# A change to a kernel

A Trainium2 kernel in raw Bass. Each change is traced through the code before it is run; then its result is given, and at the end why.

## The inputs

From the reference program:

~~~python
kernel_name = 'mk_recurrent_d1_jaxref_r2_63b9a3'
_drawn_inputs = setup_inputs
def setup_inputs(seed: int=0):
    np.random.seed(seed)
    _w = jnp.asarray
    def _L0_attn_setup():
        import jax, jax.numpy as jnp
        import numpy as np
        import math
        B, L, D, N = (8, 2048, 512, 16)
        key = jax.random.key(seed)
        k1, k2, k3, k4, k5, k6 = jax.random.split(key, 6)
        return {'x': jax.random.normal(k1, (B, L, D), dtype=jnp.float32), 'delta': jax.random.normal(k2, (D, N, 1), dtype=jnp.float32), 'alpha': jax.random.normal(k3, (D, N, 1), dtype=jnp.float32), 'beta': jax.random.normal(k4, (D, N, 1), dtype=jnp.float32), 'gamma': jax.random.normal(k5, (D, N), dtype=jnp.float32), 'omega': jax.random.normal(k6, (D,), dtype=jnp.float32)}
    _L0_attn_in = _L0_attn_setup()
    def _L0_ffn_setup():
        import jax, jax.numpy as jnp
        import numpy as np
        D_MODEL = 512
        NUM_EXPERTS = 8
        TOP_K = 2
        key = jax.random.key(seed)
        ks = jax.random.split(key, 5)
        scale = 1.0 / np.sqrt(D_MODEL)
        x = jax.random.normal(ks[0], (4, 1024, D_MODEL), dtype=jnp.float32)
        We = jax.random.uniform(ks[1], (NUM_EXPERTS, D_MODEL, D_MODEL), jnp.float32, -scale, scale)
        be = jax.random.uniform(ks[2], (NUM_EXPERTS, D_MODEL), jnp.float32, -scale, scale)
        Wg = jax.random.uniform(ks[3], (NUM_EXPERTS, D_MODEL), jnp.float32, -scale, scale)
        bg = jax.random.uniform(ks[4], (NUM_EXPERTS,), jnp.float32, -scale, scale)
        return {'x': x, 'We': We, 'be': be, 'Wg': Wg, 'bg': bg}
    _L0_ffn_in = _L0_ffn_setup()
    _d = {'L0_attn_x': _L0_attn_in['x'], 'L0_attn_delta': _L0_attn_in['delta'], 'L0_attn_alpha': _L0_attn_in['alpha'], 'L0_attn_beta': _L0_attn_in['beta'], 'L0_attn_gamma': _L0_attn_in['gamma'], 'L0_attn_omega': _L0_attn_in['omega'], 'L0_ffn_We': _L0_ffn_in['We'], 'L0_ffn_be': _L0_ffn_in['be'], 'L0_ffn_Wg': _L0_ffn_in['Wg'], 'L0_ffn_bg': _L0_ffn_in['bg']}
    _x0 = _d['L0_attn_x']
    _d['L0_attn_x'] = jax.random.normal(jax.random.fold_in(jax.random.key(seed), 1), (2, 4096, 512), dtype=_x0.dtype)
    del _x0
    return _d
def setup_inputs(seed=0):
    import zlib
    import numpy as np
    out = dict(_drawn_inputs(seed))
    spreads = {}
    factors = {'L0_ffn_be': 4.592}
    for name, (base, spread) in spreads.items():
        noise = np.random.default_rng([zlib.crc32(name.encode()), seed]).standard_normal(out[name].shape)
        drawn = base * np.exp(spread * noise) if base else spread * noise
        out[name] = jnp.asarray(drawn.astype(out[name].dtype))
    for name, factor in factors.items():
        out[name] = (out[name] * factor).astype(out[name].dtype)
    return out
~~~

## The kernel

This version passes the check below. Parts that the changes do not touch are left out, as marked.

~~~python
import concourse.bass as bass
from concourse import mybir
from contextlib import ExitStack
P = 128
D = 512
NB = 2
NT = 64
TPB = NT // NB
NS = 16
GC = P // NS
NG = D // GC
NQ = 4
GPQ = NG // NQ
NE = 8
NPAIR = NE * (NE - 1) // 2
MIN_ROUNDS = NT // 4
MAX_ROUNDS = -(-((NT * P + NPAIR * (P - 1)) // P) // 4)
NX = 4 * MAX_ROUNDS + 4
TF = 8
XS = 1024.0
TAPS_AT = 5
EPS = 1e-5
C_ID, C_TRI, C_MASK, C_DESC, C_PAIR, C_DA, C_DB, C_ONE, C_E0, C_E1, C_IOTA = (
    0, 128, 256, 264, 272, 300, 328, 356, 357, 358, 359)
NCST = 360
def program(nc, x, delta, alpha, beta, gamma, omega, weT, be, wgT, bg, cst, tok, out):
    f32, i32, bf16, f16 = mybir.dt.float32, mybir.dt.int32, mybir.dt.bfloat16, mybir.dt.float16
    ALU, ACT, AX = mybir.AluOpType, mybir.ActivationFunctionType, mybir.AxisListType
    with ExitStack() as ctx:
        def sb(name, shape, dt=f32):
            return ctx.enter_context(nc.sbuf_tensor(name, shape, dt))
        def sem(name):
            return ctx.enter_context(nc.semaphore(name))
        kr = nc.dram_tensor("kr", [D, 2 * P], f32, kind="Internal").ap()
        s_dram = nc.dram_tensor("s_rows", [NT * P, D], f32, kind="Internal").ap()
        table = nc.dram_tensor("slot_table", [NX * P, TF], f32, kind="Internal").ap()
        x_rows = x.rearrange("b l d -> (b l) d")
        out_rows = out.rearrange("b l d -> (b l) d")
        XN = sb("XN", [P, NQ, NT, P])
        R = sb("R", [P, NG, P])
        Tb = sb("Tb", [P, 2, GC, P])
        Xg = sb("Xg", [P, 2, GC, NT])
        Rg = sb("Rg", [P, 4, P])
        V = sb("V", [P, 2, 2, P])
        rhs2 = sb("rhs2", [P, 2, GC, NT])
        SC = sb("SC", [P, 2, NB, TPB + 1])
        maskcq = sb("maskcq", [P, NG, GC])
        C = sb("C", [P, NCST])
        tri16 = sb("tri16", [P, P], bf16)
        ones16 = sb("ones16", [P, P], bf16)
        wg = sb("wg", [P, NQ, NE])
        bgs = sb("bgs", [P, NE])
        om8 = sb("om8", [GC, NG])
        wmax = sb("wmax", [P, 4 * NE])
        scl = sb("scl", [P, 4])
        small = sb("small", [P, 14, NG])
        PW, SG, QP = small[:, 0:4], small[:, 4:6], small[:, 6:14]
        SLF = small[:, 12]
        ra = small[:, 0:8]
        pr28 = small[:, 8:12].rearrange("p a b -> p (a b)")[:, 0:8 * NPAIR].rearrange("p (a r) -> p a r", r=NPAIR)
        RT = sb("RT", [P, NPAIR * NT])
        CNT = sb("CNT", [P, NPAIR, NT], bf16)
        RB = sb("RB", [P, 1344])
        TOK = sb("TOK", [P, NT, TF])
        SLOT = sb("SLOT", [P, NT], i32)
        AB = sb("AB", [P, 2])
        EO = sb("EO", [1, P], i32)
# ... lines 68 to 71 left out
        carrier = sb("carrier", [1, 1])
        xnb = [m[:, u].rearrange("p a b -> p (a b)") for u in range(2) for m in (rhs2, Xg)]
        xnT = [RT[:, u * D:(u + 1) * D] for u in range(2)]
        cmask = RT[:, 2 * D:3 * D].rearrange("p (g d) -> p g d", d=GC)
        LG = RT[:, 0:D].rearrange("p (t e) -> p t e", e=NE)
        LQ = RT[:, D:2 * D].rearrange("p (t e) -> p t e", e=NE)
        LR = RT[:, 2 * D:3 * D].rearrange("p (t e) -> p t e", e=NE)
        SCAN = RT[:, :].rearrange("p (r t) -> p r t", t=NT)
        tab0 = CNT[:, :, :].rearrange("p r t -> p (r t)")[:, 0:2 * NX * TF].bitcast(f32)
        kS = [RB[0:GC, u * D:(u + 1) * D].rearrange("p (g j) -> p g j", g=4) for u in range(2)]
        cmg = RT[:, 3 * D:3 * D + 8 * GC].rearrange("p (u g d) -> p u g d", u=2, d=GC)
        OH = RB[:, 0:NPAIR * NT // 2].bitcast(bf16).rearrange("p (t r) -> p t r", r=NPAIR)
        TMP = RB[:, NPAIR * NT // 2:NPAIR * NT // 2 + NPAIR * 16].rearrange("p (t r) -> p t r", r=NPAIR)
# ... lines 85 to 89 left out
        lgS = [CNTf[0:NE, D:D + 2 * P], RB[0:NE, 2 * D:2 * D + 2 * P]]
        W16 = XN[:, 0:2].rearrange("p q t d -> p (q t d)").bitcast(f16).rearrange(
            "p (e f c h) -> p e f c h", e=NE, f=2, c=NQ)
        def lanes(memory, *counts):
            at = [memory[:, i * D:(i + 1) * D] for i in range(sum(counts))]
            return [at[sum(counts[:k]):sum(counts[:k + 1])] for k in range(len(counts))]
        early = XN[:, 2].rearrange("p t d -> p (t d)")
        BE = early[:, 0:NE * D].rearrange("p (e h) -> p e h", e=NE)
        xg, xm, xmT = lanes(early[:, NE * D:], 4, 2, 2)
        xmT = [m.bitcast(f16).rearrange("p (f k) -> p f k", f=2) for m in xmT]
        sg, og = lanes(R[:, NG // 2:].rearrange("p g j -> p (g j)"), 4, 4)
        wch = [Rg[:, :, :].rearrange("p k j -> p (k j)"), CNTf[:, 0:D]]
        stage = R[:, 0:NQ * D // P].rearrange("p g j -> p (g j)").rearrange("p (c h) -> p c h", c=NQ)
        spread = RT[:, 3 * D + 64:3 * D + 64 + P]
        ba, bb = lanes(Tb[:, :, :, :].rearrange("p u c j -> p (u c j)"), 2, 2)
        tt, = lanes(Xg[:, :, :, :].rearrange("p u c t -> p (u c t)"), 2)
        gg, = lanes(rhs2[:, :, :, :].rearrange("p u c t -> p (u c t)"), 2)
        TB = RT[:, 0:NX * TF].rearrange("p (i f) -> p i f", f=TF)
        bank = [ctx.enter_context(nc.psum_tensor(f"bank{i}", [P, D], f32)) for i in range(8)]
        pLG = bank[6][:, :].rearrange("p (t e) -> p t e", e=NE)
        s_const, s_be, s_tab = sem("s_const"), sem("s_be"), sem("s_tab")
        sc_zero = sem("sc_zero")
        tk_ready = sem("tk_ready")
        kz_out = sem("kz_out")
        lg_ev, lg_done = sem("lg_ev"), sem("lg_done")
        w_in, w_free = [sem("w_in0"), sem("w_in1")], sem("w_free")
        wm_ready, wm_done, scl_ready = sem("wm_ready"), sem("wm_done"), sem("scl_ready")
        hi_ready, lo_ready, xhi_ready, xlo_ready = sem("hi_ready"), sem("lo_ready"), sem("xhi_ready"), sem("xlo_ready")
        st_in = [sem("st_in0"), sem("st_in1")]
        s_sig = sem("s_sig")
        z_ready = sem("z_ready")
        cm_ready, pk_done, ks_ev, ks_om = sem("cm_ready"), sem("pk_done"), sem("ks_ev"), sem("ks_om")
        ks_out = [sem("ks_out0"), sem("ks_out1")]
        x_in = [sem(f"x_in{k}") for k in range(4)]
        st_ready, sd_ready, xn_norm = sem("st_ready"), sem("sd_ready"), sem("xn_norm")
        xn_placed, xT_done, xT_ev, gate_done = sem("xn_placed"), sem("xT_done"), sem("xT_ev"), sem("gate_done")
        rg_ready, xg_ready, vt_done, v_ev = sem("rg_ready"), sem("xg_ready"), sem("vt_done"), sem("v_ev")
        s1_done, s_ext, rhs2_ready = sem("s1_done"), sem("s_ext"), sem("rhs2_ready")
        t_in = [sem("t_in0"), sem("t_in1")]
        t_done, s2_done, o_ev = sem("t_done"), sem("s2_done"), sem("o_ev")
        s_out = [sem(f"s_out{q}") for q in range(NQ)]
        lg_read, m_ready, e_ready, oh_ready = sem("lg_read"), sem("m_ready"), sem("e_ready"), sem("oh_ready")
# ... lines 132 to 138 left out
        t_ready, g_ready, o_ready = sem("t_ready"), sem("g_ready"), sem("o_ready")
        block = ctx.enter_context(nc.Block())
        def col(c, n=1):
            return C[:, c:c + n]
        def need(eng, semaphore, value):
            if not isinstance(value, int) or value > 0:
                eng.wait_ge(semaphore, value)
        def experts_of(eng, n):
            both = eng.value_load(EO[0:1, bass.ds(n, 1)], min_val=0, max_val=NE * NE - 1)
            return both // NE, both % NE
        def each_round(eng, body):
            last = eng.value_load(last_round[0:1, 0:1], min_val=MIN_ROUNDS - 1, max_val=MAX_ROUNDS - 1)
            looped(eng, 0, MIN_ROUNDS, body)
            with eng.Fori(MIN_ROUNDS, MAX_ROUNDS) as i:
                with eng.If(i <= last):
                    body(i)
            return last
        def looped(eng, lo, hi, body, peel=1):
            for i in range(lo, lo + peel):
                body(i)
            if hi > lo + peel:
                with eng.Fori(lo + peel, hi) as i:
                    body(i)
        @block.sync
        def _(sp):
            x_tiles = x_rows.rearrange("(t p) (q d) -> p t q d", p=P, q=NQ)
            def tiles(i):
                for k in range(4):
                    need(sp, x_in[k], i * 16)
                    sp.dma_start(XN[:, :, bass.ds(i * 4 + k, 1), :].rearrange("p q o d -> p q (o d)"),
                                 x_tiles[:, bass.ds(i * 4 + k, 1)].rearrange("p o q d -> p (o q) d")
                                 ).then_inc(x_in[k], 16)
            tiles(0)
            sp.dma_start(C[:], cst).then_inc(s_const, 16)
            for k, a in enumerate((delta, alpha, beta, gamma)):
                sp.dma_start(PW[:, k, :], a).then_inc(s_const, 16)
            sp.dma_start(om8[:], omega).then_inc(s_const, 16)
            sp.dma_start(wg[:], wgT).then_inc(s_const, 16)
# ... lines 177 to 185 left out
            def chunks(i):
                for u in range(2):
                    need(sp, w_free, i * 2 + (u - 1))
                    sp.dma_start(wch[u].rearrange("p (o h) -> p o h", o=1), we_rows[:, bass.ds(i * 2 + u, 1), :]
                                 ).then_inc(w_in[u], 16)
            def load(i):
                tiles(i)
                chunks(i - 1)
# ... lines 194 to 196 left out
            for u in range(2):
                sp.wait_ge(ks_out[u], 16 * 8)
            kr_t = bass.AP(kr.tensor, 0, [[1, P], [2 * P, D], [1, P]])
            def blocks(i):
                for r in range(2):
                    g = i * 2 + r
                    need(sp, t_done, g - 1)
                    sp.dma_start(Tb[:, r], kr_t[:, bass.ds(g * GC, GC), :]).then_inc(t_in[r], 16)
            s_view = s_dram.rearrange("(t p) d -> p t d", p=P)
            def store_s(q, j):
                sp.wait_ge(o_ev, GPQ * (q + 1))
                sp.dma_start(s_view[:, bass.ds(j * 8, 8), q * P:(q + 1) * P], XN[:, q, bass.ds(j * 8, 8), :]
                             ).then_inc(s_out[q], 16)
            looped(sp, 0, 8, blocks)
            def half_expert(e, r):
                need(sp, lo_ready, e * 4 + (2 * r - 2))
                sp.dma_start(stage[:, 2 * r:2 * r + 2], weT[:, 2 * r:2 * r + 2, bass.ds(e, 1), :]
                             .rearrange("p c o h -> p c (o h)")).then_inc(st_in[r], 16)
            def quarter(q, m, stored):
                for r in range(2):
                    blocks(m * 2 + (GPQ // 2 * q + r))
                    if q > 1 and not (isinstance(m, int) and q == 3 and m == 3 and r == 1):
                        half_expert(m + (4 * (q - 2) + r), 1 - r)
                    for j in stored[r]:
                        store_s(q - 1, j)
# ... lines 222 to 235 left out
        def _(pool):
            G_ = nc.gpsimd
            G_.memset(V[:], 0.0)
            G_.memset(tab0, 0.0)
            pool.drain()
            G_.memset(tab0.rearrange("p (i f) -> p i f", f=TF)[:, :, 0:2].bitcast(i32), NT * P).then_inc(z_ready, 1)
            G_.memset(R[:, :, P - 1:P], 1.0)
            pool.wait_ge(s_const, 16 * 9)
            pool.wait_ge(s_sig, 1)
            G_.tensor_copy(tri16[:], col(C_TRI, P))
            G_.tensor_tensor(PW[:, 0], SG[:, 0], SG[:, 1], ALU.mult)
            G_.tensor_tensor(PW[:, 1], SG[:, 0], PW[:, 2], ALU.mult)
            G_.tensor_scalar(PW[:, 3], PW[:, 3], NS ** -0.5, None, ALU.mult)
            pool.drain()
            G_.tensor_scalar(QP[:, 0], PW[:, 0], -1.0, 1.0, ALU.mult, ALU.add)
            G_.tensor_tensor(PW[:, 2], PW[:, 3], PW[:, 1], ALU.mult)
            pool.drain()
            G_.tensor_tensor(PW[:, 3], PW[:, 2], QP[:, 0], ALU.mult)
            for k in range(7):
                w = 1 << k
                G_.tensor_tensor(R[:, :, P - 2 * w:P - w], R[:, :, P - w:P],
                                 QP[:, k].unsqueeze(2).to_broadcast([P, NG, w]), ALU.mult)
                G_.tensor_tensor(QP[:, k + 1], QP[:, k], QP[:, k], ALU.mult)
                pool.drain()
            mask = col(C_MASK, GC).unsqueeze(1).to_broadcast([P, NG, GC])
            G_.tensor_tensor(cmask, mask, PW[:, 2].unsqueeze(2).to_broadcast([P, NG, GC]), ALU.mult)
            G_.tensor_tensor(maskcq[:], mask, PW[:, 3].unsqueeze(2).to_broadcast([P, NG, GC]), ALU.mult)
            pool.drain()
            def cm(u, j):
                G_.tensor_copy(cmg[:, u], cmask[:, bass.ds(j * 4, 4), :]).then_inc(cm_ready, 1)
            cm(0, 0)
            cm(1, 1)
            kr_g = kr.rearrange("(g d) j -> d g j", d=GC)
            def taps(i, last):
                for u in range(2):
                    pool.wait_ge(ks_ev, i * 2 + (u + 1))
                    G_.tensor_tensor(kS[u][:, :, P - 1:P], kS[u][:, :, P - 1:P],
                                     om8[:, bass.ds(i * 8 + 4 * u, 4)].unsqueeze(2), ALU.add).then_inc(ks_om, 1)
                    pool.wait_ge(ks_om, i * 2 + (u + 1))
                    G_.dma_start(kr_g[:, bass.ds(i * 8 + 4 * u, 4), 0:P], kS[u]).then_inc(ks_out[u], 16)
                    if not last:
                        cm(u, i * 2 + (2 + u))
            with pool.Fori(0, 7) as i:
                taps(i, False)
            taps(7, True)
            G_.memset(SC[:], 0.0)
            G_.memset(ones16[:], 1.0).then_inc(sc_zero, 1)
            def then_dma():
                nc.gpsimd.tensor_tensor(carrier[:], C[0:1, 0:1], C[0:1, 0:1], ALU.add)
            def scatter(i):
                for k in range(8):
                    t = i * 8 + k
                    nc.gpsimd.tensor_copy(pay[:, k].bitcast(i32), TOK[:, bass.ds(t, 1), :].rearrange("p o f -> p (o f)").bitcast(i32))
                    nc.gpsimd.tensor_copy(six[:, k:k + 1], SLOT[:, bass.ds(t, 1)]).then_inc(pay_ready, 1)
                    pool.wait_ge(pay_ready, t + 1)
                    then_dma()
                    nc.gpsimd.indirect_dma_start(
                        out=table, out_offset=bass.IndirectOffsetOnAxis(ap=six[:, k:k + 1], axis=0),
                        in_=pay[:, k], in_offset=None).then_inc(sc_done, 16)
# ... lines 295 to 300 left out
            for b in range(4):
                G_.memset(xg[b], 0.0)
            pool.wait_ge(rg_ready, NG)
            for b in range(4):
                last = G_.memset(sg[b], 0.0)
            last.then_inc(g_ix, 1)
            pool.wait_ge(g_ix, 1)
            pool.wait_ge(s_tab, 32)
            def gather_x(b, n):
                nc.gpsimd.tensor_copy(gix[:, b], TB[:, bass.ds(n, 1), 0:2].bitcast(i32).rearrange("p o f -> p (o f)")
                                      ).then_inc(g_ix, 1)
                pool.wait_ge(g_ix, n + 2)
                then_dma()
                nc.gpsimd.indirect_dma_start(
                    out=xg[b], out_offset=None, in_=x_rows,
                    in_offset=bass.IndirectOffsetOnAxis(ap=gix[:, b, 0:1], axis=0),
                    bounds_check=NT * P - 1, oob_is_err=False).then_inc(gx[b], 16)
            def gather_s(b, n):
                nc.gpsimd.indirect_dma_start(
                    out=sg[b], out_offset=None, in_=s_dram,
                    in_offset=bass.IndirectOffsetOnAxis(ap=gix[:, b, 1:2], axis=0),
                    bounds_check=NT * P - 1, oob_is_err=False).then_inc(gs[b], 16)
            def give(b, n):
                nc.gpsimd.tensor_copy(oix[:, b:b + 1], TB[:, bass.ds(n, 1), 0:1].bitcast(i32).rearrange("p o f -> p (o f)")
                                      ).then_inc(o_ix, 1)
                pool.wait_ge(o_ix, n + 1)
                then_dma()
                nc.gpsimd.indirect_dma_start(
                    out=out_rows, out_offset=bass.IndirectOffsetOnAxis(ap=oix[:, b:b + 1], axis=0),
                    in_=og[b], in_offset=None,
                    bounds_check=NT * P - 1, oob_is_err=False).then_inc(o_out[b], 16)
            for n in range(4):
                gather_x(n, n)
# ... lines 334 to 337 left out
            def steps(i):
                for k in range(4):
                    n = i * 4 + k
                    if isinstance(n, int) and n == 0:
                        continue
                    pool.wait_ge(o_ready, n)
                    gather_x((k + 3) % 4, n + 3)
                    give((k + 3) % 4, n - 1)
                    gather_s((k + 3) % 4, n + 3)
# ... lines 347 to 355 left out
        def _(act):
            act.wait_ge(s_const, 16 * 9)
            nc.scalar.activation(SG, PW[:, 0:2], ACT.Sigmoid).then_inc(s_sig, 1)
            def taps(j, u, i):
                act.wait_ge(pk_done, j + 1)
                need(act, ks_out[u], i * 16)
                nc.scalar.activation(kS[u], bank[2 + u][0:GC, :].rearrange("p (g j) -> p g j", g=4),
                                     ACT.Copy).then_inc(ks_ev, 1)
            def root(i):
                act.wait_ge(st_ready, i + 1)
                nc.scalar.activation(sd[:], ve[:], ACT.Sqrt).then_inc(sd_ready, 1)
            def turned(t, b):
                act.wait_ge(xT_done, t + 1)
                need(act, gate_done, t - 1)
                nc.scalar.activation(xnT[b], bank[b][:, :], ACT.Copy).then_inc(xT_ev, 1)
            def logits(n, u):
                act.wait_ge(gate_done, n * 2 + 2)
                need(act, lg_done, n - 1)
                nc.scalar.activation(lgS[u], bank[4 + u][0:NE, 0:2 * P], ACT.Copy).then_inc(lg_ev, 1)
            def norm(i, with_taps=False):
                act.wait_ge(tk_ready, i + 1)
                for k in range(4):
                    t = i * 4 + k
                    need(act, xT_done, t - 3)
                    nc.scalar.activation(xnb[k].rearrange("p (q d) -> p q d", q=NQ),
                                         XN[:, :, bass.ds(t, 1), :].rearrange("p q o d -> p q (o d)"), ACT.Identity,
# ... lines 382 to 393 left out
            looped(act, 0, TAPS_AT, norm)
            looped(act, TAPS_AT, TAPS_AT + 8, lambda i: norm(i, True))
            looped(act, TAPS_AT + 8, NT // 4 - 1, norm, peel=0)
            norm(NT // 4 - 1)
            turned(NT - 1, 1)
            logits(NT // 2 - 1, 1)
            act.wait_ge(xn_placed, NT)
            act.wait_ge(kz_out, 32)
            def v_out(b, g):
                act.wait_ge(vt_done, g + 1)
                need(act, s1_done, g - 1)
                for o in range(2):
                    nc.scalar.activation(V[:, b, o].rearrange("p (h r) -> p h r", r=2 * NS)[:, :, o * NS:(o + 1) * NS],
                                         bank[b][:, 0:P].rearrange("p (h r) -> p h r", r=2 * NS)[:, :, o * NS:(o + 1) * NS],
                                         ACT.Copy).then_inc(v_ev, 1)
            def group_of(g):
                return XN[:, bass.ds(g // GPQ, 1), :, bass.ds(g % GPQ * GC, GC)].rearrange("p o t d -> p (o t) d")
            def power_copy(b, g):
                need(act, s2_done, g - 3)
                nc.scalar.activation(Rg[:, b], R[:, bass.ds(g, 1), :].rearrange("p o j -> p (o j)"), ACT.Copy
                                     ).then_inc(rg_ready, 1)
            def x_copy(b, g):
                need(act, t_done, g - 1)
                nc.scalar.activation(Xg[:, b], group_of(g).rearrange("p t d -> p d t"), ACT.Copy).then_inc(xg_ready, 1)
            def s_back(b, g):
                act.wait_ge(xn_placed, NT)
                act.wait_ge(s2_done, g + 1)
                nc.scalar.activation(group_of(g), bank[4 + b][:, :].rearrange("p (d t) -> p t d", d=GC),
                                     ACT.Copy).then_inc(o_ev, 1)
            act.wait_ge(w_free, 4 * NE)
            for g in range(3):
                power_copy(g, g)
            act.wait_ge(xT_done, NT)
            for g in range(2):
                x_copy(g, g)
            v_out(0, 0)
            def high_part(e, c):
                act.wait_ge(st_in[c // 2], e * 16 + 16)
                nc.scalar.activation(W16[:, bass.ds(e, 1), 0, c].rearrange("p o h -> p (o h)"), stage[:, c],
                                     ACT.Copy, scale=scl[:, 2:3]).then_inc(hi_ready, 1)
            def conv(i, split=False):
                for k in range(4):
                    g = i * 4 + k
                    if split:
                        high_part(i - NG // 8, k)
                    left = NG - 1 - g if isinstance(g, int) else NG
                    if left >= 1:
                        v_out((k + 1) % 2, g + 1)
                    if left >= 3:
                        power_copy((k + 3) % 4, g + 3)
                    if left >= 2:
                        x_copy(k % 2, g + 2)
                    s_back(k % 2, g)
            conv(0)
            act.wait_ge(m_ready, 1)
            nc.scalar.activation(ra[:, 4, :], ra[:, 3, :], ACT.Exp).then_inc(e_ready, 1)
            looped(act, 1, NG // 8, conv, peel=0)
            act.wait_ge(scl_ready, 1)
            for q in (0, 1):
                act.wait_ge(s_out[q], 16 * 8)
                looped(act, NG // 8 + 4 * q, NG // 8 + 4 * q + (4 if q == 0 else 3), lambda i: conv(i, True), peel=0)
            conv(NG // 4 - 1, True)
            act.wait_ge(s_tab, 32)
            act.wait_ge(o_ev, NG)
            def norm3(b, n, i):
                act.wait_ge(gx[b], i * 16 + 16)
                need(act, x3_done, n - 1)
                nc.scalar.activation(xm[b % 2], xg[b], ACT.Identity, bias=TB[:, bass.ds(n, 1), 4],
                                     scale=TB[:, bass.ds(n, 1), 5]).then_inc(xm_ready, 1)
            def high_x(b, n):
                act.wait_ge(x3_done, n + 1)
                need(act, mm_done, n - 1)
                nc.scalar.activation(xmT[b][:, 0], bank[b][:, :], ACT.Copy, scale=XS).then_inc(xhi_ready, 1)
            def biases(b, n):
                experts = experts_of(act, n)
                need(act, t_half, n - 1)
                for f, e, to in zip((2, 3), experts, (ba[b], bb[b])):
                    last = nc.scalar.activation(to, BE[:, bass.ds(e, 1), :].rearrange("p o h -> p (o h)"), ACT.Copy,
                                                scale=TB[:, bass.ds(n, 1), f])
                last.then_inc(b_ready, 1)
            def silu(b, n):
                act.wait_ge(t_ready, n + 1)
                need(act, o_ready, n - 1)
                nc.scalar.activation(gg[b], tt[b], ACT.Silu).then_inc(g_ready, 1)
            norm3(0, 0, 0)
# ... lines 479 to 481 left out
            def steps(i):
                for k in range(4):
                    n = i * 4 + k
                    high_x((k + 1) % 2, n + 1)
                    biases(k % 2, n)
                    if not (isinstance(n, int) and n == 0):
                        silu((k + 1) % 2, n - 1)
                    norm3((k + 2) % 4, n + 2, i + (k + 2) // 4)
# ... lines 490 to 492 left out
        def _(v):
            V_ = nc.vector
            def stats(i):
                for k in range(4):
                    v.wait_ge(x_in[k], i * 16 + 16)
                    V_.bn_stats(bst[:, k], XN[:, :, bass.ds(i * 4 + k, 1), :].rearrange("p q o d -> p q (o d)"))
            def variance(i):
                v.drain()
                for k in range(4):
                    V_.bn_aggr(mv[:, k], bst[:, k])
                v.drain()
                V_.tensor_scalar(ve[:], mv[:, :, 1], EPS, None, ALU.add).then_inc(st_ready, 1)
# ... lines 505 to 518 left out
            def chunk_maxima(i):
                for u in range(2):
                    v.wait_ge(w_in[u], i * 16 + 16)
                    V_.tensor_reduce(wmax[:, bass.ds(i * 2 + u, 1)], wch[u], AX.X, ALU.max,
                                     apply_absolute_value=True).then_inc(w_free, 1)
            def place(i):
                for k in range(4):
                    t = i * 4 + k
                    tile = XN[:, :, bass.ds(t, 1), :].rearrange("p q o d -> p q (o d)")
                    v.wait_ge(xn_norm, t + 1)
                    V_.tensor_scalar(tile, tile, TOK[:, bass.ds(t, 1), 5], TOK[:, bass.ds(t, 1), 4],
                                     ALU.mult, ALU.add).then_inc(xn_placed, 1)
            def norm(i):
                last = isinstance(i, int) and i == NT // 4 - 1
                if not last:
                    stats(i + 1)
                invert(i)
                if not last:
                    variance(i + 1)
                chunk_maxima(i)
                if not isinstance(i, int) or i > 0:
                    place(i - 1)
            stats(0)
            variance(0)
            v.wait_ge(s_const, 16 * 9)
            looped(v, 0, NT // 4 - 1, norm)
            norm(NT // 4 - 1)
            place(NT // 4 - 1)
            v.wait_ge(xn_placed, NT)
            v.wait_ge(xT_done, NT)
            v.wait_ge(sc_zero, 1)
            v.drain()
            V_.tensor_reduce(scl[:, 0:1], wmax[:], AX.X, ALU.max)
            v.drain()
            V_.tensor_copy(spread, scl[:, 0:1].to_broadcast([P, P])).then_inc(wm_ready, 1)
            def carry(g, b):
                pS = bank[2 + b][:, 0:NT]
                v.wait_ge(s1_done, g + 1)
                for s in range(NB):
                    V_.tensor_tensor_scan(
                        SC[:, b, s, 1:TPB + 1], QP[:, 7, bass.ds(g, 1)].to_broadcast([P, TPB]),
                        pS[:, s * TPB:(s + 1) * TPB], 0.0, ALU.mult, ALU.add).then_inc(s_ext, 1)
                v.drain()
                need(v, s2_done, g - 1)
                V_.tensor_tensor(
                    rhs2[:, b].rearrange("p d (s t) -> p d s t", s=NB),
                    maskcq[:, bass.ds(g, 1), :].rearrange("p o d -> p (o d)").unsqueeze(2).unsqueeze(3)
                    .to_broadcast([P, GC, NB, TPB]),
                    SC[:, b, :, 0:TPB].unsqueeze(1).to_broadcast([P, GC, NB, TPB]), ALU.mult
                ).then_inc(rhs2_ready, 1)
            bc = lambda a, n: a.unsqueeze(2).to_broadcast([P, NT, n])
            desc = col(C_DESC, NE).unsqueeze(1).to_broadcast([P, NT, NE])
            flat = lambda a: a.rearrange("p r t -> p (r t)")
            counts, scan = flat(CNT[:, :, :]), flat(SCAN)
            HALF = NPAIR * NT // 2
            def weight_scale():
                v.wait_ge(wm_done, 1)
                V_.tensor_reduce(scl[:, 0:1], bank[7][:, 0:P], AX.X, ALU.max)
                v.drain()
                V_.tensor_scalar(scl[:, 0:1], scl[:, 0:1], 2.0 ** -100, None, ALU.max)
                v.drain()
                V_.tensor_scalar(scl[:, 0:1].bitcast(i32), scl[:, 0:1].bitcast(i32), 0x7f800000, None, ALU.bitwise_and)
                v.drain()
                V_.tensor_scalar(scl[:, 1:2], scl[:, 0:1], 2.0 ** -12 / XS, None, ALU.mult)
                V_.tensor_scalar(scl[:, 3:4], scl[:, 0:1], 1.5 * 2.0 ** -13, None, ALU.mult)
                v.drain()
                V_.reciprocal(scl[:, 2:3], scl[:, 3:4])
# ... lines 586 to 588 left out
            def low_part(e, c):
                v.wait_ge(hi_ready, e * 4 + (c + 1))
                V_.scalar_tensor_tensor(out=W16[:, bass.ds(e, 1), 1, c].rearrange("p o h -> p (o h)"),
                                        in0=stage[:, c], scalar=scl[:, 2:3],
                                        in1=W16[:, bass.ds(e, 1), 0, c].rearrange("p o h -> p (o h)"),
                                        op0=ALU.mult, op1=ALU.subtract).then_inc(lo_ready, 1)
            def logits():
                v.wait_ge(lg_done, NT // 2)
                V_.tensor_tensor(LG, pLG, bgs[:, :].unsqueeze(1).to_broadcast([P, NT, NE]), ALU.add)
                v.drain()
            def greatest(m):
                V_.tensor_reduce(ra[:, m], LG, AX.X, ALU.max)
                v.drain()
                V_.tensor_tensor(LQ, LG, bc(ra[:, m], NE), ALU.is_equal)
                v.drain()
            def lowest(r):
                V_.tensor_tensor(LQ, LQ, desc, ALU.mult)
                v.drain()
                V_.tensor_reduce(ra[:, r], LQ, AX.X, ALU.max)
                v.drain()
            def without(r):
                V_.tensor_tensor(LQ, desc, bc(ra[:, r], NE), ALU.is_equal)
                v.drain()
                V_.scalar_tensor_tensor(out=LG, in0=LQ, scalar=-3.0e38, in1=LG, op0=ALU.mult, op1=ALU.add)
                v.drain()
# ... lines 614 to 629 left out
            def one_hot(h):
                for u in range(2):
                    v.wait_ge(ks_out[u], 16 * 8)
                v.wait_ge(lg_done, NT // 2)
                t = slice(h * NT // 2, (h + 1) * NT // 2)
                V_.tensor_tensor(OH[:, t], col(C_PAIR, NPAIR).unsqueeze(1).to_broadcast([P, NT // 2, NPAIR]),
                                 ra[:, 6, t].unsqueeze(2).to_broadcast([P, NT // 2, NPAIR]), ALU.is_equal
                                 ).then_inc(oh_ready, 1)
            def weights():
                v.wait_ge(e_ready, 1)
                V_.tensor_scalar(ra[:, 0], ra[:, 4], 1.0, None, ALU.add)
                V_.tensor_scalar(ra[:, 1], ra[:, 2], -1.0, 1.0, ALU.mult, ALU.add)
                v.drain()
                V_.reciprocal(ra[:, 5], ra[:, 0])
                v.drain()
                V_.tensor_tensor(ra[:, 4], ra[:, 4], ra[:, 5], ALU.mult)
                v.drain()
            def weight(f):
                k1, k2 = ((2, 1), (1, 2))[f]
                V_.tensor_tensor(ra[:, 0], ra[:, 5], ra[:, k1], ALU.mult)
                V_.tensor_tensor(ra[:, 3], ra[:, 4], ra[:, k2], ALU.mult)
                v.drain()
                V_.tensor_tensor(TOK[:, :, 2 + f], ra[:, 0], ra[:, 3], ALU.add)
                v.drain()
                V_.tensor_scalar(TOK[:, :, 6 + f], TOK[:, :, 2 + f], scl[:, 1:2], None, ALU.mult)
            def count(c):
                v.wait_ge(cnt_done, c + 1)
                V_.tensor_copy(CNT[:, :, 16 * c:16 * c + 16],
                               bank[7 - c % 2][:, 0:16 * NPAIR].rearrange("p (t r) -> p r t", r=NPAIR)
                               ).then_inc(cnt_ev, 1)
                v.drain()
            def running(h):
                V_.tensor_tensor_scan(scan[:, h * HALF:(h + 1) * HALF], col(C_ONE).to_broadcast([P, HALF]),
                                      counts[:, h * HALF:(h + 1) * HALF],
                                      scan[:, HALF - 1:HALF] if h else 0.0, ALU.mult, ALU.add)
                v.drain()
            def before_tile():
                V_.tensor_tensor(scan, scan, counts, ALU.subtract)
                v.drain()
# ... lines 669 to 693 left out
            def first_slot():
                V_.tensor_tensor(SCAN, SCAN, pr28[:, 3].unsqueeze(2).to_broadcast([P, NPAIR, NT]), ALU.add)
                v.drain()
# ... lines 697 to 709 left out
            def slot(c):
                v.wait_ge(pre_done, c + 1)
                V_.tensor_tensor(TMP, bank[7 - c % 2][:, 0:16 * NPAIR].rearrange("p (t r) -> p t r", r=NPAIR),
                                 SCAN[:, :, 16 * c:16 * c + 16].rearrange("p r t -> p t r"), ALU.add
                                 ).then_inc(pre_ev, 1)
                v.drain()
                V_.tensor_tensor(TMP, TMP, OH[:, 16 * c:16 * c + 16], ALU.mult)
                v.drain()
                V_.tensor_reduce(SLF[:, 16 * c:16 * c + 16], TMP, AX.X, ALU.add)
                v.drain()
# ... lines 720 to 734 left out
            def tile_experts():
                v.wait_ge(eo_done, 1)
                V_.tensor_copy(EO[:], bank[6][0:1, 0:P]).then_inc(eo_ready, 1)
            g = 0
            def then(*parts):
                nonlocal g
                carry(g, g % 2)
                g += 1
                for part, *args in parts:
                    part(*args)
# ... lines 745 to 772 left out
            v.wait_ge(s_tab, 32)
            v.wait_ge(o_ev, NG)
            def low_x(b, n):
                v.wait_ge(xhi_ready, n + 1)
                V_.scalar_tensor_tensor(out=xmT[b][:, 1], in0=bank[b][:, :], scalar=XS, in1=xmT[b][:, 0],
                                        op0=ALU.mult, op1=ALU.subtract).then_inc(xlo_ready, 1)
            def bias(b, n):
                v.wait_ge(b_ready, n + 1)
                V_.tensor_tensor(ba[b], ba[b], bb[b], ALU.add).then_inc(b_used, 1)
            def combine_a(b, n):
                v.wait_ge(b_used, n + 1)
                v.wait_ge(mm_done, n + 1)
                need(v, g_ready, n - 1)
                V_.scalar_tensor_tensor(out=tt[b], in0=bank[2 + b][:, :], scalar=TB[:, bass.ds(n, 1), 6], in1=ba[b],
                                        op0=ALU.mult, op1=ALU.add).then_inc(t_half, 1)
            def combine_b(b, n):
                v.wait_ge(t_half, n + 1)
                V_.scalar_tensor_tensor(out=tt[b], in0=bank[4 + b][:, :], scalar=TB[:, bass.ds(n, 1), 7], in1=tt[b],
                                        op0=ALU.mult, op1=ALU.add).then_inc(t_ready, 1)
            def final(b, n, i):
                v.wait_ge(gs[b], i * 16 + 16)
                v.wait_ge(g_ready, n + 1)
                V_.tensor_tensor(gg[b % 2], gg[b % 2], sg[b], ALU.mult)
                v.drain()
                need(v, o_out[b], i * 16)
                V_.tensor_tensor(og[b], gg[b % 2], xg[b], ALU.add).then_inc(o_ready, 1)
            low_x(0, 0)
            def steps(i):
                for k in range(4):
                    n = i * 4 + k
                    first = isinstance(n, int) and n == 0
                    if not first:
                        combine_a((k + 1) % 2, n - 1)
                    low_x((k + 1) % 2, n + 1)
                    if not first:
                        combine_b((k + 1) % 2, n - 1)
                    bias(k % 2, n)
                    if not first:
                        final((k + 3) % 4, n - 1, i if k > 0 else i - 1)
# ... lines 812 to 814 left out
            final(3, last * 4 + 3, last)
        @block.tensor
        def _(pe):
            ident = col(C_ID, P)
            pe.wait_ge(s_const, 16 * 9)
            def taps(j, u):
                pe.wait_ge(cm_ready, j + 1)
                need(pe, ks_ev, j - 1)
                for k in range(4):
                    last = nc.tensor.matmul(bank[2 + u][0:GC, k * P:(k + 1) * P], cmg[:, u, k],
                                            R[:, bass.ds(j * 4 + k, 1), :].rearrange("p o j -> p (o j)"),
                                            start=True, stop=True)
                last.then_inc(pk_done, 1)
            def turn(t, b):
                pe.wait_ge(xn_norm, t + 1)
                need(pe, xT_ev, t - 1)
                for c in range(NQ):
                    last = nc.tensor.transpose(bank[b % 2][:, c * P:(c + 1) * P], xnb[b][:, c * P:(c + 1) * P], ident)
                last.then_inc(xT_done, 1)
            def gate(t, b, n, u, k):
                pe.wait_ge(xT_ev, t + 1)
                if k == 0:
                    need(pe, lg_ev, n - 1)
                for c in range(NQ):
                    last = nc.tensor.matmul(bank[4 + u][0:NE, k * P:(k + 1) * P], wg[:, c], xnT[b][:, c * P:(c + 1) * P],
                                            start=(c == 0), stop=(c == NQ - 1))
                last.then_inc(gate_done, 1)
            def gate_turn(n, u):
                pe.wait_ge(lg_ev, n + 1)
                for k in range(2):
                    last = nc.tensor.matmul(bank[6][:, bass.ds(n * 2 * NE + k * NE, NE)], lgS[u][:, k * P:(k + 1) * P],
                                            ident[0:NE, 0:NE], start=True, stop=True)
                last.then_inc(lg_done, 1)
            def norm(i, with_taps=False):
                first = isinstance(i, int) and i == 0
                for k in range(4):
                    turn(i * 4 + k, k)
                    if not (first and k == 0):
                        gate(i * 4 + (k - 1), (k - 1) % 2, i * 2 + (k + 1) // 2 - 1, (k + 1) // 2 % 2 ^ 1, (k - 1) % 2)
                    if k % 2 == 1 and not (first and k == 1):
                        gate_turn(i * 2 + (k // 2 - 1), 1 - k // 2)
                    if with_taps and k % 2 == 0:
                        taps(i * 2 + (k // 2 - 2 * TAPS_AT), k // 2)
            looped(pe, 0, TAPS_AT, norm)
            looped(pe, TAPS_AT, TAPS_AT + 8, lambda i: norm(i, True), peel=1)
            looped(pe, TAPS_AT + 8, NT // 4, norm, peel=0)
            gate(NT - 1, 1, NT // 2 - 1, 1, 1)
            gate_turn(NT // 2 - 1, 1)
            def v_turn(g, k):
                pe.wait_ge(rg_ready, g + 1)
                need(pe, v_ev, g * 2 - 2)
                nc.tensor.transpose(bank[k % 2][:, 0:P], Rg[:, k], ident).then_inc(vt_done, 1)
            def states(g, k):
                pe.wait_ge(xg_ready, g + 1)
                pe.wait_ge(v_ev, g * 2 + 2)
                need(pe, s_ext, g * 2 - 2)
                for h in range(4):
                    for o in range(2):
                        last = nc.tensor.matmul(bank[2 + k % 2][32 * h:32 * h + 32, 0:NT],
                                                V[:, k % 2, o, 32 * h:32 * h + 32], Xg[:, k % 2, 2 * h + o],
                                                start=(o == 0), stop=(o == 1))
                last.then_inc(s1_done, 1)
            def within(g, k, i):
                pe.wait_ge(t_in[k % 2], i * 32 + 16 * (k // 2 + 1))
                need(pe, o_ev, g - 1)
                for c in range(GC):
                    last = nc.tensor.matmul(bank[4 + k % 2][:, c * NT:(c + 1) * NT], Tb[:, k % 2, c], Xg[:, k % 2, c],
                                            start=(c == 0), stop=False)
                last.then_inc(t_done, 1)
            def before(g, k):
                pe.wait_ge(rhs2_ready, g + 1)
                nc.tensor.matmul(bank[4 + k % 2][:, :], Rg[:, k], rhs2[:, k % 2].rearrange("p d t -> p (d t)"),
                                 start=False, stop=True).then_inc(s2_done, 1)
            def conv(i):
                for k in range(4):
                    g = i * 4 + k
                    more = not (isinstance(g, int) and g == NG - 1)
                    if more:
                        v_turn(g + 1, (k + 1) % 4)
                    within(g, k, i)
                    if more:
                        states(g + 1, (k + 1) % 4)
                    before(g, k)
                    if isinstance(g, int):
                        after(g)
            oh = OH.rearrange("p t r -> p (t r)")
            def pairs(c, weights, done):
                nc.tensor.matmul(bank[7 - c % 2][:, 0:16 * NPAIR], weights[:],
                                 oh[:, c * 16 * NPAIR:(c + 1) * 16 * NPAIR], start=True, stop=True).then_inc(done, 1)
            def after(g):
                if g == 0:
                    pe.wait_ge(wm_ready, 1)
                    nc.tensor.matmul(bank[7][:, 0:P], spread, ident, start=True, stop=True).then_inc(wm_done, 1)
                for c in {5: (0, 1), 6: (2, 3)}.get(g, ()):
                    pe.wait_ge(oh_ready, 2)
                    need(pe, cnt_ev, c - 1)
                    pairs(c, ones16, cnt_done)
                for c in {10: (0, 1), 13: (2,), 14: (3,)}.get(g, ()):
                    pe.wait_ge(cnt_ev, 4)
                    need(pe, pre_ev, c - 1)
                    pairs(c, tri16, pre_done)
                if g == 19:
                    pe.wait_ge(ab_ready, 1)
                    pe.wait_ge(pre_ev, 4)
                    nc.tensor.matmul(bank[6][0:1, 0:P], AB[:, 0:1], ident, start=True, stop=True).then_inc(eo_done, 1)
            v_turn(0, 0)
            states(0, 0)
            for i in range(5):
                conv(i)
            looped(pe, 5, NG // 4 - 1, conv, peel=0)
            conv(NG // 4 - 1)
            def turn3(n, b):
                pe.wait_ge(xm_ready, n + 1)
                need(pe, xlo_ready, n - 1)
                for c in range(NQ):
                    last = nc.tensor.transpose(bank[b][:, c * P:(c + 1) * P], xm[b][:, c * P:(c + 1) * P], ident)
                last.then_inc(x3_done, 1)
            def products(n, b, ea, eb):
                pe.wait_ge(xlo_ready, n + 1)
                need(pe, t_ready, n - 1)
                for c in range(NQ):
                    for y, e in ((2, ea), (4, eb)):
                        for f in range(2):
                            nc.tensor.matmul(bank[y + b][:, :], xmT[b][:, 0, c * P:(c + 1) * P],
                                             W16[:, bass.ds(e, 1), f, c].rearrange("p o h -> p (o h)"),
                                             start=(c == 0 and f == 0), stop=False)
                    for y, e in ((2, ea), (4, eb)):
                        last = nc.tensor.matmul(bank[y + b][:, :], xmT[b][:, 1, c * P:(c + 1) * P],
                                                W16[:, bass.ds(e, 1), 0, c].rearrange("p o h -> p (o h)"),
                                                start=False, stop=(c == NQ - 1))
                last.then_inc(mm_done, 1)
            pe.wait_ge(lo_ready, NQ * NE)
            pe.wait_ge(eo_ready, 1)
            turn3(0, 0)
            def steps(i):
                for k in range(4):
                    n = i * 4 + k
                    ea, eb = experts_of(pe, n)
                    turn3(n + 1, (k + 1) % 2)
                    products(n, k % 2, ea, eb)
            each_round(pe, steps)
def constants():
# ... lines 957 to 960 left out
    c[:, C_TRI:C_TRI + P] = p[:, None] < p[None, :]
    c[:, C_MASK:C_MASK + GC] = p[:, None] // NS == np.arange(GC)
    c[:, C_DESC:C_DESC + NE] = NE - np.arange(NE)
    pairs = [(a, b) for a in range(NE) for b in range(a + 1, NE)]
    c[:, C_PAIR:C_PAIR + NPAIR] = 1 + np.arange(NPAIR)
    for k, at in ((0, C_DA), (1, C_DB)):
        c[:, at:at + NPAIR - 1] = np.diff([pair[k] for pair in pairs])
    c[:, C_ONE] = 1
    c[:, C_E0] = p // NS % 2 == 0
    c[:, C_E1] = p // NS % 2 == 1
    c[:, C_IOTA] = p * P
# ... lines 972 to 975 left out
def kernel(L0_attn_x, L0_attn_delta, L0_attn_alpha, L0_attn_beta, L0_attn_gamma, L0_attn_omega,
# ... lines 977 to 979 left out
    from concourse.bass_utils import run_bass_kernel_spmd as run
    states = lambda a: np.ascontiguousarray(np.asarray(a).reshape(NG, P).T)
    cst, tok = constants()
    arrays = {
        "x": np.ascontiguousarray(L0_attn_x),
        "delta": states(L0_attn_delta), "alpha": states(L0_attn_alpha),
        "beta": states(L0_attn_beta), "gamma": states(L0_attn_gamma),
        "omega": np.ascontiguousarray(np.asarray(L0_attn_omega).reshape(NG, GC).T),
        "weT": np.ascontiguousarray(np.asarray(L0_ffn_We).reshape(NE, D, NQ, P).transpose(3, 2, 0, 1)),
        "be": np.ascontiguousarray(L0_ffn_be),
# ... lines 990 to 994 left out
    args = [nc.dram_tensor(f"in_{n}", a.shape, mybir.dt.from_np(a.dtype), kind="ExternalInput").ap()
            for n, a in arrays.items()]
    out = nc.dram_tensor("out", L0_attn_x.shape, mybir.dt.float32, kind="ExternalOutput").ap()
# ... lines 998 to 1001 left out
~~~

## The check

Each version is built for the chip and then run in the instruction-level simulator with its race detector on. The run must end, and the outputs must be finite and agree with the reference within bounds. A version can fail by a data race, a semaphore race, a deadlock, NaN or inf, wrong values, a read of memory that it has not written, or a refusal by the build. The simulator fills memory that was never written with NaN and refuses most reads of bytes that still belong to an earlier tile.

## Change 1, to the kernel above

~~~diff
--- before.py
+++ after.py
@@ -44,7 +44,7 @@
         V = sb("V", [P, 2, 2, P])
         rhs2 = sb("rhs2", [P, 2, GC, NT])
         SC = sb("SC", [P, 2, NB, TPB + 1])
-        maskcq = sb("maskcq", [P, NG, GC])
+        maskcq = sb("maskcq", [P, NG, 2])
         C = sb("C", [P, NCST])
         tri16 = sb("tri16", [P, P], bf16)
         ones16 = sb("ones16", [P, P], bf16)
@@ -259,7 +259,8 @@
                 pool.drain()
             mask = col(C_MASK, GC).unsqueeze(1).to_broadcast([P, NG, GC])
             G_.tensor_tensor(cmask, mask, PW[:, 2].unsqueeze(2).to_broadcast([P, NG, GC]), ALU.mult)
-            G_.tensor_tensor(maskcq[:], mask, PW[:, 3].unsqueeze(2).to_broadcast([P, NG, GC]), ALU.mult)
+            G_.tensor_tensor(maskcq[:], col(C_E0, 2).unsqueeze(1).to_broadcast([P, NG, 2]),
+                             PW[:, 3].unsqueeze(2).to_broadcast([P, NG, 2]), ALU.mult)
             pool.drain()
             def cm(u, j):
                 G_.tensor_copy(cmg[:, u], cmask[:, bass.ds(j * 4, 4), :]).then_inc(cm_ready, 1)
@@ -561,10 +562,10 @@
                 v.drain()
                 need(v, s2_done, g - 1)
                 V_.tensor_tensor(
-                    rhs2[:, b].rearrange("p d (s t) -> p d s t", s=NB),
+                    rhs2[:, b, 0:2].rearrange("p d (s t) -> p d s t", s=NB),
                     maskcq[:, bass.ds(g, 1), :].rearrange("p o d -> p (o d)").unsqueeze(2).unsqueeze(3)
-                    .to_broadcast([P, GC, NB, TPB]),
-                    SC[:, b, :, 0:TPB].unsqueeze(1).to_broadcast([P, GC, NB, TPB]), ALU.mult
+                    .to_broadcast([P, 2, NB, TPB]),
+                    SC[:, b, :, 0:TPB].unsqueeze(1).to_broadcast([P, 2, NB, TPB]), ALU.mult
                 ).then_inc(rhs2_ready, 1)
             bc = lambda a, n: a.unsqueeze(2).to_broadcast([P, NT, n])
             desc = col(C_DESC, NE).unsqueeze(1).to_broadcast([P, NT, NE])
@@ -883,8 +884,12 @@
                 last.then_inc(t_done, 1)
             def before(g, k):
                 pe.wait_ge(rhs2_ready, g + 1)
-                nc.tensor.matmul(bank[4 + k % 2][:, :], Rg[:, k], rhs2[:, k % 2].rearrange("p d t -> p (d t)"),
-                                 start=False, stop=True).then_inc(s2_done, 1)
+                for h in range(4):
+                    q = slice(32 * h, 32 * h + 32)
+                    last = nc.tensor.matmul(bank[4 + k % 2][:, 2 * h * NT:(2 * h + 2) * NT], Rg[q, k],
+                                            rhs2[q, k % 2, 0:2].rearrange("p d t -> p (d t)"),
+                                            start=False, stop=(h == 3))
+                last.then_inc(s2_done, 1)
             def conv(i):
                 for k in range(4):
                     g = i * 4 + k
~~~

### Trace

1. The hunks in order.
   - Hunk 1: `maskcq` shrinks from `[P, NG, GC]` to `[P, NG, 2]`, that is from 64·8·4 = 2048 to 512 bytes per partition.
   - Hunk 2: the GpSimd write of `maskcq[:]` takes `col(C_E0, 2)` in place of the eight-column mask.
   - Hunk 3: `carry` writes `rhs2[:, b, 0:2]` with shape [P, 2, NB, TPB] and reads `maskcq` and `SC`. It touches `s2_done` and `rhs2_ready`.
   - Hunk 4: `before` becomes four matmuls. Each has K = 32 rows at partitions 32h, all 128 output partitions, and columns 128h to 128h+127 of bank 4 + k%2. Only the last increments `s2_done`.

2. The size of `maskcq`. NG = 512/8 = 64. The printed users are the GpSimd write and the read in `carry`, and both now use two columns. The tensor got smaller, so space is no question.

3. Does `col(C_E0, 2)` hold the right pair? The offset tuple ends `..., 356, 357, 358, 359`, so C_E0 = 357 and C_E1 = 358 are adjacent. `constants` writes `c[:, C_E0] = p // NS % 2 == 0` and `c[:, C_E1] = p // NS % 2 == 1`. Column 0 is 1 on partitions 0-15, 32-47 and so on; column 1 is 1 on the others. The operands broadcast to [P, 64, 2], which matches the output. C is in SBUF, and `pool.wait_ge(s_const, 16 * 9)` stands before the read. `PW[:, 3]` was written before the seven-trip loop with its drains. This closes.

4. Does VectorE see `maskcq` after GpSimd wrote it? Pool runs the write, a drain, the taps, and then `G_.memset(ones16[:], 1.0).then_inc(sc_zero, 1)`. VectorE has `v.wait_ge(sc_zero, 1)` before the first `carry`. The ordering is that of the old tensor.

5. The algebra of the new product. The old form gave column block c the sum over p of Rg[p, j]·mask[p, c]·gamma[p]·SC[p, t], nonzero only on partitions 16c to 16c+15.
   - h = 0: rows 0-31, columns 0-127, so blocks 0 and 1. Block 0 takes the E0 column (partitions 0-15), block 1 the E1 column (16-31).
   - h = 2: rows 64-95, columns 256-383, so blocks 4 and 5. Block 4 takes 64-79 (64//16 = 4, even), block 5 takes 80-95.
   - h = 3: rows 96-127, columns 384-511, so blocks 6 and 7, partitions 96-111 and 112-127.
   All eight blocks receive exactly their old nonzero terms. The moving operand `rhs2[q, k % 2, 0:2]` flattens to 2·64 = 128 columns, matching `2 * h * NT:(2 * h + 2) * NT`.

6. Does any reader touch `rhs2` blocks 2 to 7? In the convolution only `before` reads it, blocks 0 and 1. `xnb` uses the memory earlier, written by the ScalarE normalisation before the transposes read it. `gg` uses it later: `silu` writes the full `gg[b]` before `final` reads it. No unwritten data is read.

7. The accumulate bits. `within(0, 0)` writes bank 4 with `start=(c == 0)`. The c = 0 matmul clears the bits of the whole bank on all four quadrants, and c = 1 to 7 find clear bits and overwrite. After c = 7 all 512 columns are set. The four new matmuls have `start=False`, so each adds to its 128 columns. `stop=(h == 3)` falls on the last; the Trainium skill's PSUM page says the last flag has no observable effect on the chip. Values stay right if the four writes land.

8. Semaphore counts. `rhs2_ready` still rises once per group. `s2_done` rises once per group, on h = 3: after g = 0 it is 1, after g = 31 it is 32, after g = 63 it is 64. `s_back` waits g + 1, and `power_copy` waits `g - 3` for its own argument. The arguments balance. Matmuls finish in program order, so one increment on the fourth covers the first three for the readers on other engines. VectorE's rewrite of `rhs2[:, b]` still waits `s2_done` at g - 1. There is no deadlock and no semaphore race.

9. Is each operand legal? `Rg[q, k]` is [32, 128] and the moving operand is [32, 128], both fp32 in SBUF at the same starts 0, 32, 64 and 96. These are legal row positions. The output starts at partition 0 and stays inside one 2 KiB bank.

10. What orders the four matmuls against each other? Each takes 32 contraction rows at a different start partition, so each sits in a different row tile of the array: (0, 0), (32, 0), (64, 0), (96, 0). The output of each is `bank[4 + k % 2][:, ...]`, all 128 partitions of one bank. For g = 0 all four write bank 4; for g = 1, bank 5; for g = 63, bank 5 again. The loop holds no wait between them; the only wait is `pe.wait_ge(rhs2_ready, g + 1)` in front.
   The Trainium skill's TensorE page states that matmuls on distinct row groups run concurrently, starting about 4 ns apart. Each streams 128 columns, so their writes overlap.
   The skill's PSUM page states that different row tiles may not access one bank at the same time, that software must order them, and that two such writes of one tiling mode into one bank and quadrant raise the collision error at 4 or more fp32 columns per matmul. The rule goes by bank and quadrant, so the disjoint columns 0-127, 128-255, 256-383 and 384-511 do not separate them. In-order completion does not keep them apart either, since they are in flight together.

11. Did the old code have this shape? The old `before` used all 128 rows in one matmul. `states` tiles only the output partitions (`32 * h:32 * h + 32`), with all rows contracted, so its tiles are column tiles, which may share a bank. `gate_turn` contracts partitions 0-7, always row tile 0. The four-row-tile pattern into one bank is new, with no ordering in the printed lines.

12. Weighing. Values, counts, mask constants and buffer reuse all close. One fault remains: in `before`, the h = 0 and h = 1 matmuls write bank 4 from different row tiles with nothing between them, at the first group and at every later one. If the check follows this rule, the first failure is a PSUM bank conflict at g = 0. The remaining doubt is whether the simulator's race detector models concurrency inside TensorE; if it takes TensorE as strictly serial, the result is numerically right. The forecast is a data race in the form of a bank conflict.

Verdict before the run: it fails with a data race (chance of passing: 35 in 100).

### Result

The version failed with a data race.

~~~text
PsumBankConflict: PSUM bank conflict (core 0): PE WRITE(bank4) and the earlier PE WRITE(bank4) both use PSUM bank 4, partitions 0-31, and nothing orders them: the earlier instruction is PE instruction #667 and engine PE is only synchronized with PE instructions through #650. PSUM collision: two Tensor Engine matmuls from different row tiles (stationary operands at SBUF partitions 0 and 32, tiling mode 32x128) write the same PSUM bank quadrant (partitions 0-127 and 0-127) without ordering. The PE array runs different row tiles of one tiling mode concurrently; on trn2 this is NRT error 1004 (PSUM_COLLISION) at 4 or more fp32 columns per matmul and silently wrong sums at 1-2 columns.
Prior Instruction I-5059 :  PE Matmult wait:S[rhs2_ready]>=1 out=[dt.float32@bank4_set:[[512, 128], [1, 128]]] in=[dt.float32@rhs2_set:[[1024, 32], [1, 128]], dt.float32@Rg_set:[[512, 32], [1, 128]]] start_tensor_calc=False stop_tensor_calc=False tile_size=(32, 128) tile_position=(0, 0) 
Current Instruction I-5060 :  PE Matmult out=[dt.float32@bank4_set+128:[[512, 128], [1, 128]]] in=[dt.float32@rhs2_set+32768:[[1024, 32], [1, 128]], dt.float32@Rg_set+16384:[[512, 32], [1, 128]]] start_tensor_calc=False stop_tensor_calc=False tile_size=(32, 128) tile_position=(32, 0) 
~~~

## Trying a fix

Step 10 found this fault. PE instruction #667 is h = 0 of group 0, at partitions 0-31; the next matmul, h = 1 with stationary operand at partition 32, also writes bank4. PE is synchronized only through #650, so each row tile must wait for its predecessor's completion.

~~~diff
--- before.py
+++ after.py
@@ -128,4 +128,5 @@
         t_in = [sem("t_in0"), sem("t_in1")]
         t_done, s2_done, o_ev = sem("t_done"), sem("s2_done"), sem("o_ev")
+        s2_part = sem("s2_part")
         s_out = [sem(f"s_out{q}") for q in range(NQ)]
         lg_read, m_ready, e_ready, oh_ready = sem("lg_read"), sem("m_ready"), sem("e_ready"), sem("oh_ready")
@@ -887,8 +888,9 @@
                 for h in range(4):
                     q = slice(32 * h, 32 * h + 32)
-                    last = nc.tensor.matmul(bank[4 + k % 2][:, 2 * h * NT:(2 * h + 2) * NT], Rg[q, k],
-                                            rhs2[q, k % 2, 0:2].rearrange("p d t -> p (d t)"),
-                                            start=False, stop=(h == 3))
-                last.then_inc(s2_done, 1)
+                    if h > 0:
+                        pe.wait_ge(s2_part, g * 3 + h)
+                    nc.tensor.matmul(bank[4 + k % 2][:, 2 * h * NT:(2 * h + 2) * NT], Rg[q, k],
+                                     rhs2[q, k % 2, 0:2].rearrange("p d t -> p (d t)"),
+                                     start=False, stop=(h == 3)).then_inc(s2_part if h < 3 else s2_done, 1)
             def conv(i):
                 for k in range(4):
~~~

Each group adds three to s2_part, and h waits for 3g + h, exactly the completions before it, ending at 192. s2_done still rises once per group. The next write of the same bank, in within(g + 2), waits for o_ev, which follows s2_done. Remaining risks are one more semaphore and a hidden fault in the switch between full-row and 32-row matmuls or in the single stop flag; both look small. Chance of passing: 86 in 100.

The patched version passed the check.

The run confirms that ordering the four row tiles by completion ends the conflict and that no second fault stood behind it in the check; the patched version was not run on a chip. The patch cures the fault: `pe.wait_ge(s2_part, g * 3 + h)` puts real order between the writes. It gives up the overlap of the four tiles and keeps the two-column mask and the 32-row products. The printed code shows no other place to mend.

## Why change 1 failed

The rule is in the message and on the Trainium skill's PSUM and TensorE pages: matmuls in different row tiles of one tiling mode run concurrently, and software must keep them from writing one PSUM bank and quadrant together. Before the change, `before` was one 128-row matmul, so it had no second row tile.

A chip would be harmed: at 128 fp32 columns per matmul, the error is 1004.

The trace in hindsight. The forecast was right. Step 10 decided it: four start partitions, one bank, no wait between the matmuls, and a rule that disregards the disjoint columns. Step 11 supports it: the old code did not have this pattern. The doubt in step 12, whether the checker models concurrency inside TensorE, is settled: it does. Step 12 is wrong where it puts the conflict in bank 4 at every later group: the output is `bank[4 + k % 2]`, so odd groups meet it in bank 5, as step 10 says. Step 5 also misnames a factor: what it calls gamma[p] is `PW[:, 3]`, which by then holds a product of the scaled gamma with other terms. Its partition and column argument does not depend on that. The patched version keeps the two-column mask and the four row-tiled products in one bank, and it passed, which supports the closures of steps 3, 5, 6 and 7.

To carry over. When a full-height matmul is split along its contraction rows into pieces at different 32-partition starts, check that no two pieces write the same PSUM bank and quadrant without ordering. The same check is due for any two matmuls in different row tiles of one tiling mode, whether or not they were split from one. Disjoint columns of that bank and in-order completion do not separate them.
